# A change to a kernel

A Trainium2 kernel in raw Bass. Each change is traced through the code before it is run; then its result is given, and at the end why.

## The inputs

From the reference program:

~~~python
kernel_name = 'mk_seq_preln_d1_jaxref_r8_f4f777'
_drawn_inputs = setup_inputs
def setup_inputs(seed: int=0):
    np.random.seed(seed)
    _w = jnp.asarray
    def _L0_attn_setup():
        import jax, jax.numpy as jnp
        import numpy as np
        import math
        D = 128
        H = 16
        HEAD_D = D // H
        T = 256
        B = 4
        key = jax.random.key(seed)
        k1, k2, k3 = jax.random.split(key, 3)
        x = jax.random.normal(k1, (B, T, D), dtype=jnp.float32)
        w_attn = jax.random.normal(k2, (D, D + 2 * HEAD_D), dtype=jnp.float32) * (1.0 / math.sqrt(D))
        w_proj = jax.random.normal(k3, (D, D), dtype=jnp.float32) * (1.0 / math.sqrt(D))
        return {'x': x, 'w_attn': w_attn, 'w_proj': w_proj}
    _L0_attn_in = _L0_attn_setup()
    def _L0_ffn_setup():
        import jax, jax.numpy as jnp
        import numpy as np
        DIM = 128
        HEADS = 8
        NUM_EXPERTS = 8192
        NUM_KEYS = 32
        DIM_KEY = 64
        TOPK = 16
        def _rmsnorm(v, g):
            scale = jnp.sqrt(jnp.asarray(v.shape[-1], v.dtype))
            n = jnp.maximum(jnp.linalg.norm(v, axis=-1, keepdims=True), 1e-12)
            return v / n * g * scale
        key = jax.random.key(seed)
        ks = jax.random.split(key, 6)
        B, N = (2, 64)
        x = jax.random.normal(ks[0], (B, N, DIM), dtype=jnp.float32)
        gamma = jnp.ones((DIM,), dtype=jnp.float32)
        wq = jax.random.normal(ks[1], (2 * HEADS * DIM_KEY, DIM), dtype=jnp.float32) * 0.02
        keys = jax.random.normal(ks[2], (HEADS, NUM_KEYS, 2, DIM_KEY), dtype=jnp.float32) * 0.02
        table_down = jax.random.normal(ks[3], (NUM_EXPERTS, DIM), dtype=jnp.float32) * 0.02
        table_up = jax.random.normal(ks[4], (NUM_EXPERTS, DIM), dtype=jnp.float32) * 0.02
        return {'x': x, 'gamma': gamma, 'wq': wq, 'keys': keys, 'table_down': table_down, 'table_up': table_up}
    _L0_ffn_in = _L0_ffn_setup()
    _d = {'L0_attn_x': _L0_attn_in['x'], 'L0_attn_w_attn': _L0_attn_in['w_attn'], 'L0_attn_w_proj': _L0_attn_in['w_proj'], 'L0_ffn_gamma': _L0_ffn_in['gamma'], 'L0_ffn_wq': _L0_ffn_in['wq'], 'L0_ffn_keys': _L0_ffn_in['keys'], 'L0_ffn_table_down': _L0_ffn_in['table_down'], 'L0_ffn_table_up': _L0_ffn_in['table_up']}
    _x0 = _d['L0_attn_x']
    _d['L0_attn_x'] = jax.random.normal(jax.random.fold_in(jax.random.key(seed), 1), (16, 256, 128), dtype=_x0.dtype)
    del _x0
    return _d
def setup_inputs(seed=0):
    import zlib
    import numpy as np
    out = dict(_drawn_inputs(seed))
    spreads = {'L0_ffn_gamma': (1.0, 0.6)}
    factors = {'L0_ffn_wq': 8.0, 'L0_ffn_keys': 8.0, 'L0_ffn_table_down': 8.0, 'L0_ffn_table_up': 8.0}
    for name, (base, spread) in spreads.items():
        noise = np.random.default_rng([zlib.crc32(name.encode()), seed]).standard_normal(out[name].shape)
        drawn = base * np.exp(spread * noise) if base else spread * noise
        out[name] = jnp.asarray(drawn.astype(out[name].dtype))
    for name, factor in factors.items():
        out[name] = (out[name] * factor).astype(out[name].dtype)
    return out
~~~

## The kernel

This version passes the check below. Parts that the changes do not touch are left out, as marked.

~~~python
import concourse.bass as bass
from concourse import mybir
from contextlib import ExitStack
# ... lines 4 to 9 stand in the diff
P = 128
BATCHES, T, D = 16, 256, 128
TILES = T // P
H, HD = 16, 8
FH, KEYS, DK = 8, 32, 64
EXPERTS = KEYS * KEYS
CH = EXPERTS // P
TOPK = 16
LISTS = 2 * FH
LN_EPS = 1e-5
# ... lines 20 to 25 stand in the diff
RANKED = 8
NEAR_BLOCKS = ((0, 2, 1, 7), (2, 2, 1, 4))
FAR_BLOCK = (4, 4, 1, 2)
NEAR = KEYS + sum(na * nb for _, na, _, nb in NEAR_BLOCKS)
PAIRS = NEAR + FAR_BLOCK[1] * FAR_BLOCK[3] + KEYS
RANK_X, RANK_Y = 23, 31
BANK = 512
ATT_STEPS = 12
WIDE_STEPS = 6
BUFS = 3
def later(batch):
    return not isinstance(batch, int) or batch > 0
def held(eng, value):
    return value if isinstance(value, int) else eng.to_reg(value)
def build(nc, x, w_attn, w_proj, gamma, wq, keys, down, up, consts, out):
    ctx = ExitStack()
    with ctx:
        def sb(name, shape, dt=FP32):
            return ctx.enter_context(nc.sbuf_tensor(name, shape, dt))
        raised = {}
        def signal(name, per_batch=1):
            sem = ctx.enter_context(nc.semaphore(name))
            raised[sem] = per_batch
            return sem
        def at(sem, batch, n):
            return batch * raised[sem] + n
        def every(sem, batch):
            return at(sem, batch, raised[sem])
        q_scratch = nc.dram_tensor("q_scratch", (P, 3, T), BF16, kind="Internal").ap()
        SEL = P + 2 * BANK + T
        ident = sb("ident", [P, P])
        cb = sb("cb", [P, SEL], BF16)
        ident_bf = cb[:, 0:P]
        mask_q = cb[:, P:P + BANK].rearrange("p (n k) -> p n k", k=P)
        mask_t = cb[:, P + BANK:P + 2 * BANK].rearrange("p (n k) -> p n k", k=P)
# ... lines 61 to 66 stand in the diff
        wkey = sb("wkey", [P, LISTS * KEYS])
        wdt = sb("wdt", [P, EXPERTS])
        wu = sb("wu", [P, CH, D])
        xin = sb("xin", [P, TILES, D])
        stat1 = sb("stat1", [P, TILES, 6])
        mv1 = sb("mv1", [P, TILES, 2])
        rstd1 = sb("rstd1", [P, TILES])
# ... lines 74 to 109 left out
        unit = sb("unit", [P, 1])
        neg_unit = sb("neg_unit", [P, 1])
        unit_inv = sb("unit_inv", [P, 1])
        pieces = sb("pieces", [P, TILES, FH, 2, 2 * KEYS], FP16)
        pieces_t = sb("pieces_t", [P, TILES, FH, P], FP16)
        ranked = sb("ranked", [P, TILES, FH, RANK_Y + RANKED + 1])
        best = ranked[:, :, :, 0:TOPK]
# ... lines 117 to 120 left out
        cut = sb("cut", [P, TILES, FH])
        shifted = sb("shifted", [P, TILES, FH, TOPK])
        exps = sb("exps", [P, TILES, FH, TOPK])
        total = sb("total", [P, TILES, FH])
        log_total = sb("log_total", [P, TILES, FH])
        neg_lse = sb("neg_lse", [P, TILES, FH])
        prob = sb("prob", [P, TILES * FH, EXPERTS])
        acc = sb("acc", [P, TILES, EXPERTS])
# ... lines 129 to 131 left out
        consts_f, wqs, keyt, wkey_sq, all_ones = [
            prob[:, :, :].rearrange("p a b -> p (a b)")[0:rows, end - width:end] for rows, width, end in (
                (P, SEL + EXPERTS, SEL + EXPERTS), (DK, LISTS * D, 6 * EXPERTS), (DK, LISTS * KEYS, 13 * BANK),
                (P, LISTS * KEYS, 14 * BANK), (P, P, 15 * BANK))]
        score = [ctx.enter_context(nc.psum_tensor(f"score{n}", [P, EXPERTS], FP32)) for n in range(BUFS)]
        att = [score[2][:, n * BANK:(n + 1) * BANK] for n in range(2)]
        misc = [ctx.enter_context(nc.psum_tensor(f"misc{n}", [P, BANK], FP32)) for n in range(2)]
# ... lines 139 to 145 left out
        setup_dve = signal("setup_dve")
# ... lines 147 to 179 left out
        proj_made = signal("proj_made")
        xres_in = signal("xres_in", 16)
        x2_made = signal("x2_made")
        ln2_step = signal("ln2_step", 6)
        scale2_made = signal("scale2_made")
        xn_made = signal("xn_made", 2)
        xn_tp = signal("xn_tp")
# ... lines 187 to 193 stand in the diff
        piece_tp = signal("piece_tp", 2)
        piece_t_made = signal("piece_t_made", 2)
        hidden = signal("hidden", 2)
        act_made = signal("act_made", 2)
        KEY_STEPS = LISTS + FH
        SEARCHES = TILES * LISTS
        SUM_STEPS = len(NEAR_BLOCKS) + 3
        PAIR_STEPS = SUM_STEPS + 3 * FH
        size_made = signal("size_made")
        cut_made = signal("cut_made")
        key_step = signal("key_step", TILES * KEY_STEPS)
# ... lines 205 to 215 stand in the diff
        acc_added = signal("acc_added", TILES * (FH - 1))
        late_added = signal("late_added", FH - 1)
        x2_copied = signal("x2_copied", 16)
        x2_moved = signal("x2_moved", 16)
        xn_kept_in = signal("xn_kept_in", 16)
        acc_tp = signal("acc_tp", 2)
# ... lines 222 to 236 left out
        def _(eng):
            x_v = x.rearrange("b (j p) d -> b p j d", p=P)
            out_v = out.rearrange("b (j p) d -> b p j d", p=P)
            def load_x(b):
                value = held(eng, at(xhat_made, b, 0))
                if later(b):
                    eng.wait_ge(setup_dve, 1)
                    eng.wait_ge(xhat_made, value)
                eng.dma_start(xin[:, :, :], x_v[b]).then_inc(x_in, 16)
            def load_residual(b):
                value = held(eng, at(proj_made, b, 0))
                if later(b):
                    eng.wait_ge(setup_dve, 1)
                    eng.wait_ge(proj_made, value)
                eng.dma_start(xres[:, :, :], x_v[b]).then_inc(xres_in, 16)
            def store_pieces(b):
                value = held(eng, every(qk_high, b))
                read = held(eng, at(stack_in, b, 0))
                eng.wait_ge(qk_high, value)
                eng.wait_ge(qk_middle, value)
                eng.wait_ge(qk_low, value)
# ... lines 258 to 261 left out
            def look_ahead(b):
                used = held(eng, at(max_scores, b, 0))
                stored = held(eng, every(scratch_in, b))
# ... lines 265 to 275 left out
            def stack_pieces(b):
                used = held(eng, at(att_scores, b, 0))
                stored = held(eng, every(scratch_in, b))
# ... lines 279 to 287 left out
            def place_max_row(b):
                value = held(eng, every(max_t_made, b))
                used = held(eng, at(att_scores, b, 0))
                eng.wait_ge(max_t_made, value)
# ... lines 292 to 295 left out
            def age_x2(b):
                copied = held(eng, every(x2_copied, b))
                read = held(eng, at(fin_made, b, 0))
# ... lines 299 to 302 left out
            def copy_x2(b):
                made = held(eng, every(x2_made, b))
                moved = held(eng, at(x2_moved, b, 0))
# ... lines 306 to 309 left out
            def keep_xn(b):
                made = held(eng, every(xn_t_made, b))
                used = held(eng, at(hidden, b, 0))
# ... lines 313 to 316 left out
            def store(b):
                value = held(eng, every(fin_made, b))
                eng.wait_ge(setup_dve, 1)
                eng.wait_ge(fin_made, value)
                eng.dma_start(out_v[b], fin[:, :, :]).then_inc(out_stored, 16)
            def prologue():
# ... lines 323 to 331 left out
                eng.wait_ge(setup_dve, 3)
# ... lines 333 to 368 left out
        def _(eng):
            def make_xhat(b):
# ... lines 371 to 376 left out
                eng.tensor_tensor(xhat[:, :, :], xin[:, :, :], mv1[:, :, 0:1].broadcast_to([P, TILES, D]),
                                  ALU.subtract).then_inc(x_centred, 1)
                eng.wait_ge(rstd1_made, every(rstd1_made, b))
                eng.wait_ge(x_centred, every(x_centred, b))
                eng.tensor_tensor(xhat[:, :, :], xhat[:, :, :], rstd1[:, :].unsqueeze(2).broadcast_to([P, TILES, D]),
                                  ALU.mult).then_inc(xhat_made, 1)
            def qk_low_piece(b):
# ... lines 384 to 388 left out
                eng.tensor_tensor(qk_piece[:, 2, :], qk_rest[:, :], qk_piece[:, 1, :],
                                  ALU.subtract).then_inc(qk_low, 1)
            def make_xn(b):
# ... lines 392 to 398 left out
                value = held(eng, every(scale2_made, b))
                eng.wait_ge(setup_pool, 1)
                eng.wait_ge(scale2_made, value)
                for j in range(TILES):
                    eng.tensor_scalar(xn[:, j, :], x2[:, j, :], mv2[:, j, 0:1], scale2[:, j:j + 1],
                                      ALU.subtract, ALU.mult).then_inc(xn_made, 1)
            def sim_low_piece(b, j):
# ... lines 406 to 409 left out
                eng.tensor_tensor(pieces[:, j, :, 1, :], v, pieces[:, j, :, 0, :],
                                  ALU.subtract).then_inc(sim_low, 1)
            def add_head(b, j, h):
                eng.wait_ge(prob_masked, at(prob_masked, b, j * FH + h + 1))
                if h == 1:
                    if later(b):
                        eng.wait_ge(acc_tp, at(acc_tp, b, 0))
                    so_far = prob[:, j * FH, :]
# ... lines 418 to 420 left out
                eng.tensor_tensor(acc[:, j, :], so_far, prob[:, j * FH + h, :], ALU.add).then_inc(acc_added, 1)
            def prologue():
# ... lines 423 to 434 left out
                eng.wait_ge(unit_step, 3)
                eng.tensor_tensor(unit_inv[:, :], unit[:, :], half_neg[:, 0:1], ALU.pow).then_inc(unit_step, 1)
# ... lines 437 to 462 left out
        def _(eng):
            def xhat_back(b):
# ... lines 465 to 467 left out
                eng.activation(xhat_t[:, :], misc[1][:, 0:T], ACT.Copy).then_inc(xhat_t_made, 1)
            def qk_high_piece(b):
# ... lines 470 to 474 left out
                eng.activation(qk_piece[:, 0, :], misc[1][:, :], ACT.Copy).then_inc(qk_high, 1)
# ... lines 476 to 478 left out
            def v_back(b):
# ... lines 480 to 482 left out
                eng.activation(v_next[:, :, :], misc[0][:, 0:TILES * HD].rearrange("p (j e) -> p j e", e=HD),
                               ACT.Copy).then_inc(v_next_made, 1)
            def copy_v(b):
                if later(b):
                    eng.wait_ge(av_made, at(av_made, b, 0))
                else:
                    eng.wait_ge(setup_pool, 5)
                eng.wait_ge(v_next_made, every(v_next_made, b))
                eng.activation(v_blocks[:, :, :].rearrange("p j (m w) -> p j m w", m=4)[:, :, :, 0:HD],
                               v_next[:, :, :].unsqueeze(2).broadcast_to([P, TILES, 4, HD]),
                               ACT.Copy).then_inc(v_copied, 1)
            def max_scores_back(b, w):
                eng.wait_ge(max_scores, at(max_scores, b, w + 1))
                if w == 0 and later(b):
                    eng.wait_ge(max_step, at(max_step, b, 0))
                src = score[1 + w % 2]
                if w < 2:
                    dst = halves[0][:, 8 * w:8 * w + 8, 0, :]
                    src = src[:, :].rearrange("p (h k) -> p h k", h=8)
                else:
                    dst = late_scores[:, 4 * (w - 2):4 * (w - 1), :].rearrange("p h k -> p (h k)")
                    src = src[:, :]
                eng.activation(dst, src, ACT.Copy).then_inc(max_kept, 1)
            def max_back(b):
# ... lines 507 to 509 left out
                eng.activation(max_t[:, :], misc[0][0:H * TILES, 0:P], ACT.Copy).then_inc(max_t_made, 1)
            def att_exp(b, u):
# ... lines 512 to 518 left out
                eng.activation(dst, att[u % 2][:, :], ACT.Exp, scale=float(HD) ** -0.5).then_inc(att_probs, 1)
            def invert_sums(b):
# ... lines 521 to 523 left out
                eng.activation(y_t[:, :], misc[0][:, T:2 * T], ACT.Ln).then_inc(y_log, 1)
                eng.wait_ge(y_log, every(y_log, b))
                eng.activation(y_t[:, :], y_t[:, :], ACT.Exp, scale=-1.0).then_inc(y_inverse, 1)
            def x2_back(b):
# ... lines 528 to 531 left out
                eng.activation(x2[:, :, :].rearrange("p j d -> p (j d)"), misc[1][:, 0:TILES * D],
                               ACT.Copy).then_inc(x2_made, 1)
            def fin_back(b):
# ... lines 535 to 537 left out
                eng.activation(fin[:, :, :].rearrange("p j d -> p (j d)"), misc[1][:, 0:TILES * D],
                               ACT.Copy).then_inc(fin_made, 1)
            def xn_back(b):
# ... lines 541 to 544 left out
                eng.activation(xn_t[:, :], misc[0][:, 0:T], ACT.Copy).then_inc(xn_t_made, 1)
            def sim_back(b, j):
# ... lines 547 to 550 left out
                eng.activation(sim[:, j, :], misc[1 - j][:, :], ACT.Copy).then_inc(sim_kept, 1)
# ... lines 552 to 557 left out
            def pieces_back(b, j):
# ... lines 559 to 561 left out
                eng.activation(pieces_t[:, j, :, :].rearrange("p h t -> p (h t)"),
                               misc[0][:, :].bitcast(FP16), ACT.Copy).then_inc(piece_t_made, 1)
            def activate(b, j):
                if j == 0:
                    eng.preload_act_table_set("gelu_and_others")
                eng.wait_ge(hidden, at(hidden, b, 2))
                eng.activation(act_t[:, :, j * P:(j + 1) * P], score[j][:, :].rearrange("p (c t) -> p c t", t=P),
                               ACT.Gelu).then_inc(act_made, 1)
                if j == 1:
                    eng.preload_act_table_set("natural_log_exp_and_others")
            def place_tops(b):
# ... lines 573 to 600 stand in the diff
                qk_high_piece(0)
                v_back(0)
                copy_v(0)
                qk_middle_piece(0)
                xhat_back(1)
                for w in range(WIDE_STEPS):
                    max_scores_back(0, w)
# ... lines 608 to 615 left out
                for w in range(2):
                    max_scores_back(1, w)
                x2_back(0)
                for w in range(2, WIDE_STEPS):
                    max_scores_back(1, w)
# ... lines 621 to 625 left out
                copy_v(1)
# ... lines 627 to 630 left out
            def iteration(i, d, f, a, m, p):
# ... lines 632 to 635 left out
                    place_tops(i)
                if a:
                    for u in range(7, ATT_STEPS):
                        att_exp(i + 1, u)
                if d and f:
                    activate(i - 1, 0)
                    activate(i - 1, 1)
# ... lines 643 to 655 stand in the diff
                if f:
# ... lines 657 to 668 stand in the diff
                    activate(i, 0)
# ... lines 670 to 681 stand in the diff
                    sim_back(i + 1, 1)
                if f:
                    pair_probs(i, 0, 3)
                if a:
                    sim_high_piece(i + 1, 0)
                if f:
                    pair_probs(i, 0, 4)
# ... lines 689 to 697 left out
                if p:
                    qk_middle_piece(i + 3)
                if f:
                    pair_probs(i, 0, 7)
                if m:
                    max_back(i + 2)
# ... lines 704 to 709 stand in the diff
                    fin_back(i - 1)
            schedule(eng, prologue, iteration)
        @block.vector
        def _(eng):
            def ln1(b):
                eng.wait_ge(x_in, every(x_in, b))
                for j in range(TILES):
                    eng.bn_stats(stat1[:, j, :], xin[:, j, :]).then_inc(ln1_step, 1)
                value = held(eng, at(ln1_step, b, TILES))
                if later(b):
                    eng.wait_ge(setup_dve, 1)
                eng.wait_ge(ln1_step, value)
# ... lines 722 to 726 left out
                eng.tensor_scalar(ln_tmp[:, :], mv1[:, :, 1], LN_EPS, None, ALU.add).then_inc(ln1_step, 1)
            def qk_remainder(b):
# ... lines 729 to 732 left out
                eng.tensor_tensor(qk_rest[:, :], misc[1][:, :], qk_piece[:, 0, :],
                                  ALU.subtract).then_inc(qk_rest_made, 1)
            def fold_max(b, first, last):
                if first == 0:
                    eng.wait_ge(max_kept, every(max_kept, b))
                    eng.tensor_tensor(halves[0][:, :, 1, :], late_scores[:, :, 0:P], late_scores[:, :, P:T],
                                      ALU.max).then_inc(max_step, 1)
                for n in range(max(first, 1), min(last, 5)):
                    eng.wait_ge(max_step, at(max_step, b, n))
                    wide = halves[n - 1][:, :, :, :].rearrange("p h j k -> p (h j) k")
                    half = wide.shape[2] // 2
                    eng.tensor_tensor(halves[n][:, :, :, :].rearrange("p h j k -> p (h j) k"), wide[:, :, 0:half],
                                      wide[:, :, half:2 * half], ALU.max).then_inc(max_step, 1)
                if last < 6:
                    return
                eng.wait_ge(max_step, at(max_step, b, 5))
                if later(b):
                    eng.wait_ge(max_tp, at(max_tp, b, 0))
                eng.tensor_reduce(neg_max[:, :, :], halves[4][:, :, :, :], AX.X, ALU.max,
                                  negate=True).then_inc(max_step, 1)
            def make_y(b):
                eng.wait_ge(av_made, every(av_made, b))
                eng.wait_ge(y_inverse, every(y_inverse, b))
                eng.tensor_tensor(y_t[:, :], misc[0][:, 0:T], y_t[:, :], ALU.mult).then_inc(y_t_made, 1)
            def norm_x2(b):
                eng.wait_ge(x2_made, every(x2_made, b))
                if later(b):
                    eng.wait_ge(scale2_made, at(scale2_made, b, 0))
                    eng.wait_ge(xn_made, at(xn_made, b, 0))
                for j in range(TILES):
                    eng.bn_stats(stat2[:, j, :], x2[:, j, :]).then_inc(ln2_step, 1)
                value = held(eng, at(ln2_step, b, TILES))
                eng.wait_ge(setup_dve, 1)
                eng.wait_ge(ln2_step, value)
                for j in range(TILES):
                    eng.bn_aggr(mv2[:, j, :], stat2[:, j, :]).then_inc(ln2_step, 1)
                eng.wait_ge(ln2_step, at(ln2_step, b, 2 * TILES))
                eng.tensor_scalar(bounded[:, :], mv2[:, :, 1], LN_EPS, 1e-24 / D, ALU.add,
                                  ALU.mult).then_inc(ln2_step, 1)
                eng.wait_ge(ln2_step, at(ln2_step, b, 2 * TILES + 1))
                eng.tensor_tensor(bounded[:, :], mv2[:, :, 1], bounded[:, :], ALU.max).then_inc(ln2_step, 1)
            def select_keys(b):
                for j in range(TILES):
                    value = held(eng, at(sim_kept, b, j + 1))
                    eng.wait_ge(setup_dve, 1)
                    eng.wait_ge(sim_kept, value)
# ... lines 779 to 782 left out
                for j in range(TILES):
                    value = held(eng, at(key_step, b, j * LISTS + FH))
                    eng.wait_ge(setup_dve, 1)
                    eng.wait_ge(key_step, value)
# ... lines 787 to 790 left out
            def sum_pairs(b, j):
# ... lines 792 to 794 left out
                tops = misc[1][:, j * P:(j + 1) * P].rearrange("p (h k) -> p h k", k=2 * RANKED)
                first_x, tops_y = tops[:, :, 0:1], tops[:, :, RANKED:2 * RANKED]
                xs = sim[:, j, :].rearrange("p (h a k) -> p h a k", a=2, k=KEYS)[:, :, 0, :]
                eng.tensor_tensor(near[:, :, 0:KEYS], xs, tops_y[:, :, 0:1].broadcast_to([P, FH, KEYS]),
                                  ALU.add).then_inc(pair_step, 1)
                def block(whole, col, a0, na, b0, nb):
                    dst = whole[:, :, col:col + na * nb].rearrange("p h (a b) -> p h a b", b=nb)
                    xs = tops_x[:, :, a0:a0 + na].unsqueeze(3).broadcast_to([P, FH, na, nb])
                    ys = tops_y[:, :, b0:b0 + nb].unsqueeze(2).broadcast_to([P, FH, na, nb])
                    eng.tensor_tensor(dst, xs, ys, ALU.add).then_inc(pair_step, 1)
                    return col + na * nb
# ... lines 806 to 811 stand in the diff
            def select_pairs(b, j):
                n = j * PAIR_STEPS
                value = held(eng, at(pair_step, b, n + len(NEAR_BLOCKS) + 1))
                eng.wait_ge(setup_dve, 1)
                eng.wait_ge(pair_step, value)
                n += SUM_STEPS
                for h in range(FH):
                    eng.max(best[:, j, h, 0:8], near[:, h, :]).then_inc(pair_step, 1)
                for half in range(2):
                    value = held(eng, at(pair_step, b, n + (half + 1) * FH // 2))
                    eng.wait_ge(setup_dve, 1)
                    eng.wait_ge(pair_step, value)
                    for h in range(half * FH // 2, (half + 1) * FH // 2):
                        eng.match_replace(cand[:, h, 0:NEAR], best[:, j, h, 0:8], near[:, h, :],
                                          LOWEST).then_inc(pair_step, 1)
                n += FH
                for half in range(2):
                    value = held(eng, at(pair_step, b, n + (half + 1) * FH // 2))
                    eng.wait_ge(setup_dve, 1)
# ... lines 831 to 845 stand in the diff
                                  apply_absolute_value=True).then_inc(size_made, 1)
            def place_cut(b):
                value = held(eng, every(size_made, b))
                eng.wait_ge(setup_dve, 1)
# ... lines 850 to 868 stand in the diff
            def add_late_head(h):
                g = FH + h
                eng.wait_ge(prob_masked, at(prob_masked, BATCHES - 1, g + 1))
                if h == 1:
                    eng.wait_ge(acc_tp, at(acc_tp, BATCHES - 1, 0))
                else:
                    eng.wait_ge(late_added, h - 1)
                so_far = prob[:, FH, :] if h == 1 else acc[:, 1, :]
                eng.tensor_tensor(acc[:, 1, :], so_far, prob[:, g, :], ALU.add).then_inc(late_added, 1)
            def gate(b, j):
# ... lines 879 to 883 left out
                eng.tensor_tensor(gated_t[:, :, toks], score[j][:, :].rearrange("p (c t) -> p c t", t=P),
                                  act_t[:, :, toks], ALU.mult).then_inc(gated, 1)
            def prologue():
# ... lines 887 to 892 left out
                eng.tensor_copy(cb[:, :], consts_f[:, 0:SEL]).then_inc(setup_dve, 1)
                eng.tensor_copy(ident_h[:, :], consts_f[:, 0:P]).then_inc(setup_dve, 1)
                eng.tensor_copy(sel[:, :], consts_f[:, SEL:SEL + EXPERTS]).then_inc(setup_dve, 1)
# ... lines 896 to 898 left out
                fold_max(0, 0, 6)
                ln1(2)
                eng.wait_ge(wkey_made, 1)
                eng.tensor_scalar(wkey[:, :], score[0][:, BANK:2 * BANK], gam[:, 0:1], None,
                                  ALU.mult).then_inc(wkey_read, 1)
                eng.wait_ge(wkey_read, 1)
                eng.tensor_tensor(wkey_sq[:, :], wkey[:, :], wkey[:, :], ALU.mult).then_inc(unit_step, 1)
                eng.wait_ge(weights_in, 6 * 16)
                eng.tensor_scalar(wdt[:, :], wdt[:, :], gam[:, 0:1], None, ALU.mult).then_inc(setup_done, 1)
                eng.wait_ge(norms_made, 1)
                eng.tensor_reduce(unit[:, :], score[0][:, 0:BANK], AX.X, ALU.max).then_inc(unit_step, 1)
                eng.wait_ge(unit_step, 2)
# ... lines 911 to 919 stand in the diff
                fold_max(1, 0, 6)
                qk_remainder(2)
            def iteration(i, d, f, a, m, p):
                if f:
# ... lines 924 to 964 stand in the diff
                    mask(i, 0, 4)
                    mask(i, 0, 5)
                if p:
                    qk_remainder(i + 3)
                if f:
                    mask(i, 0, 6)
# ... lines 971 to 981 left out
        def _(eng):
            def fold_keys():
                eng.wait_ge(weights_in, 6 * 16)
                for l in range(LISTS):
                    ins = eng.matmul(score[0][:, BANK + l * KEYS:BANK + (l + 1) * KEYS], wqs[:, l * D:(l + 1) * D],
                                     keyt[:, l * KEYS:(l + 1) * KEYS], start=True, stop=True)
                ins.then_inc(wkey_made, 1)
            def two_transposes(bank, src, sig):
                for j in range(TILES):
                    ins = eng.transpose(bank[:, j * P:(j + 1) * P], src[:, j, :], ident[:, :])
                ins.then_inc(sig, 1)
            def xhat_transpose(b, reader, of_batch):
                eng.wait_ge(xhat_made, every(xhat_made, b))
                eng.wait_ge(reader, every(reader, of_batch))
                two_transposes(misc[1], xhat, xhat_tp)
            def project_qkv(b, reader, of_batch):
                eng.wait_ge(xhat_t_made, every(xhat_t_made, b))
                eng.wait_ge(reader, every(reader, of_batch))
                eng.matmul(misc[1][:, 0:T], wa[:, 0:D], xhat_t[:, :], start=True, stop=True)
                eng.matmul(misc[1][:, T:2 * T], wa[:, 2 * HD:D + 2 * HD], xhat_t[:, :],
                           start=True, stop=True).then_inc(qk_made, 1)
                for j in range(TILES):
                    ins = eng.matmul(misc[0][:, j * HD:(j + 1) * HD], xhat_t[:, j * P:(j + 1) * P],
                                     wa[:, D + HD:D + 2 * HD], start=True, stop=True)
                ins.then_inc(v_made, 1)
            def scores_for_max(b, w, d=False):
# ... lines 1008 to 1016 left out
                for u in (2 * w, 2 * w + 1):
                    bank = score[1 + w % 2][:, (u % 2) * BANK:(u % 2 + 1) * BANK]
# ... lines 1019 to 1023 left out
                    ins = eng.matmul(late, ident_bf, mask_q[:, 0:nh, :], start=False, stop=True)
                ins.then_inc(max_scores, 1)
            def max_transpose(b, reader, of_batch):
                eng.wait_ge(max_step, every(max_step, b))
                eng.wait_ge(reader, every(reader, of_batch))
                eng.transpose(misc[0][0:H * TILES, 0:P], neg_max[:, :, :].rearrange("p h j -> p (h j)"),
# ... lines 1030 to 1050 left out
            def weigh_values(b, j, reader, of_batch):
# ... lines 1052 to 1057 left out
                for m in range(4):
                    for n in range(2):
                        for g in range(4):
                            block = (one_blocks[:, :] if n else v_blocks[:, j, :])[:, 32 * m:32 * m + 32]
                            rows = misc[0][32 * g:32 * g + 32, n * T:(n + 1) * T]
                            if j == 0:
                                eng.matmul(rows, block, probs0[:, 4 * g + m, :], start=m + n == 0, stop=False)
                            else:
                                ins = eng.matmul(rows[:, P:T], block, probs1[:, 4 * g + m, :], start=False,
                                                 stop=m + n == 4)
                if j == 1:
                    ins.then_inc(av_made, 1)
            def project_y(b, reader, of_batch):
                eng.wait_ge(y_t_made, every(y_t_made, b))
                eng.wait_ge(reader, every(reader, of_batch))
                for j in range(TILES):
                    eng.matmul(misc[1][:, j * D:(j + 1) * D], y_t[:, j * P:(j + 1) * P], wp[:, :],
                               start=j == 0, stop=False)
                eng.wait_ge(xres_in, every(xres_in, b))
                for j in range(TILES):
                    ins = eng.matmul(misc[1][:, j * D:(j + 1) * D], ident[:, :], xres[:, j, :],
                                     start=False, stop=j == TILES - 1)
                ins.then_inc(proj_made, 1)
            def xn_transpose(b, reader, of_batch):
                eng.wait_ge(xn_made, every(xn_made, b))
                eng.wait_ge(reader, every(reader, of_batch))
                two_transposes(misc[0], xn, xn_tp)
            def key_scores(b, j, reader, of_batch):
                eng.wait_ge(reader, every(reader, of_batch))
                eng.wait_ge(xn_t_made, every(xn_t_made, b))
                eng.matmul(misc[1 - j][:, :], xn_t[:, j * P:(j + 1) * P], wkey[:, :],
                           start=True, stop=True).then_inc(sim_made, 1)
            def hidden_units(b, j, chunks, source):
# ... lines 1091 to 1096 left out
                for c in chunks:
                    ins = eng.matmul(score[j][:, c * P:(c + 1) * P], wdt[:, c * P:(c + 1) * P],
                                     source[:, j * P:(j + 1) * P], start=True, stop=True)
                if chunks[-1] == CH - 1:
                    ins.then_inc(hidden, 1)
            def piece_transposes(b, j, reader, value):
                eng.wait_ge(sim_kept, every(sim_kept, b))
                eng.wait_ge(reader, value)
                eng.wait_ge(sim_low, at(sim_low, b, j + 1))
                dst = misc[0][:, :].bitcast(FP16)
                for h in range(FH):
                    ins = eng.transpose(dst[:, h * P:(h + 1) * P],
                                        pieces[:, j, h, :, :].rearrange("p s k -> p (s k)"), ident_h[:, :])
                ins.then_inc(piece_tp, 1)
            def pair_scores(b, j, h, a, m):
# ... lines 1112 to 1117 stand in the diff
                    if later(b):
                        eng.wait_ge(gated, at(gated, b - 1, g + 1))
                    elif g == 1:
                        eng.wait_ge(max_kept, at(max_kept, b + 2, WIDE_STEPS - 1))
                elif g == 2 and m:
                    eng.wait_ge(max_kept, every(max_kept, b + 2))
                elif g == 2 and a:
                    eng.wait_ge(att_probs, every(att_probs, b + 1))
                elif g == 2:
                    eng.wait_ge(prob_masked, at(prob_masked, b - 1, TILES * FH - 1))
                else:
# ... lines 1129 to 1135 stand in the diff
                eng.wait_ge(prob_masked, every(prob_masked, b))
                eng.wait_ge(act_made, at(act_made, b, j + 1))
                if j == 1 and m:
                    eng.wait_ge(max_kept, at(max_kept, b + 3, WIDE_STEPS - 1))
                if j == 1 and isinstance(b, int) and b == BATCHES - 1:
                    eng.wait_ge(late_added, FH - 1)
                else:
                    eng.wait_ge(acc_added, at(acc_added, b, (FH - 1) * (j + 1)))
                for c in range(CH):
                    ins = eng.transpose(score[j][:, c * P:(c + 1) * P], acc[:, j, c * P:(c + 1) * P], ident[:, :])
                ins.then_inc(acc_tp, 1)
            def expert_output(b, j, chunks, reader, of_batch):
# ... lines 1148 to 1150 left out
                for c in chunks:
                    eng.matmul(misc[1][:, j * D:(j + 1) * D], gated_t[:, c, j * P:(j + 1) * P],
                               wu[:, c, :], start=c + j == 0, stop=False)
                if chunks[-1] == CH - 1:
# ... lines 1155 to 1160 left out
                    eng.matmul(misc[1][:, j * D:(j + 1) * D], ident[:, :], residual[:, j, :],
                               start=False, stop=j == TILES - 1).then_inc(down_made, 1)
            def keep_busy(bank, count):
                for _ in range(count):
                    eng.matmul(bank[:, 0:T], ident_h[:, :], sel[:, 0:T], start=True, stop=True)
            def prologue():
# ... lines 1167 to 1171 left out
                eng.wait_ge(setup_dve, 3)
                keep_busy(score[1], 40)
# ... lines 1174 to 1178 left out
                keep_busy(score[1], 16)
                eng.wait_ge(unit_step, 1)
                eng.matmul(score[0][:, 0:BANK], all_ones[:, :], wkey_sq[:, :], start=True,
# ... lines 1182 to 1199 left out
            def iteration(i, d, f, a, m, p):
# ... lines 1201 to 1226 left out
                if a:
                    if f:
                        eng.wait_ge(pair_step, at(pair_step, i, PAIR_STEPS + SUM_STEPS))
# ... lines 1230 to 1269 left out
                if p:
                    eng.wait_ge(v_next_made, every(v_next_made, i + 3))
                    keep_busy(misc[0], 2)
                if f:
                    pair_scores(i, 0, 7, a, m)
                if p:
                    keep_busy(misc[0], 2)
# ... lines 1277 to 1297 left out
                if f:
                    for h in range(4, FH):
                        pair_scores(i, 1, h, a, m)
                        if m:
                            keep_busy(misc[0], 4)
            schedule(eng, prologue, iteration)
def constants():
# ... lines 1305 to 1309 left out
    pair = np.arange(EXPERTS)
# ... lines 1311 to 1313 left out
def kernel(L0_attn_x, L0_attn_w_attn, L0_attn_w_proj, L0_ffn_gamma, L0_ffn_wq, L0_ffn_keys,
# ... lines 1315 to 1318 left out
    arrays = {
# ... lines 1320 to 1325 left out
        "down": np.asarray(L0_ffn_table_down)[:EXPERTS].T,
        "up": np.asarray(L0_ffn_table_up)[:EXPERTS],
# ... lines 1328 to 1337 left out
~~~

## The check

Each version is built for the chip and then run in the instruction-level simulator with its race detector on. The run must end, and the outputs must be finite and agree with the reference within bounds. A version can fail by a data race, a semaphore race, a deadlock, NaN or inf, wrong values, a read of memory that it has not written, or a refusal by the build. The simulator fills memory that was never written with NaN and refuses most reads of bytes that still belong to an earlier tile.

## Change 1, to the kernel above

~~~diff
--- before.py
+++ after.py
@@ -4,6 +4,7 @@
 FP32 = mybir.dt.float32
 BF16 = mybir.dt.bfloat16
 FP16 = mybir.dt.float16
+INT32 = mybir.dt.int32
 ALU = mybir.AluOpType
 ACT = mybir.ActivationFunctionType
 AX = mybir.AxisListType
@@ -20,6 +21,7 @@
 MASKED = -float(2 ** 100)
 LOWEST = -3.0e38
 SIM_PEAK = float(2 ** 15)
+EXPONENT = 0x7f800000
 Q_PIECE = (0, 0, 0, 1, 1, 2)
 K_PIECE = (0, 1, 2, 0, 1, 0)
 STACK = len(Q_PIECE) * HD
@@ -61,6 +63,7 @@
         ones_row = cb[0:1, P + 2 * BANK:SEL]
         ident_h = sb("ident_h", [P, P], FP16)
         sel = sb("sel", [P, EXPERTS], FP16)
+        sel_unit = sb("sel_unit", [P, EXPERTS], BF16)
         wa = sb("wa", [P, D + 2 * HD])
         wp = sb("wp", [P, D])
         gam = sb("gam", [P, 1])
@@ -187,7 +190,9 @@
         xn_t_made = signal("xn_t_made")
         sim_made = signal("sim_made", 2)
         sim_kept = signal("sim_kept", 2)
-        unit_step = signal("unit_step", 6)
+        unit_step = signal("unit_step", 9)
+        sel_made = signal("sel_made")
+        cut_scaled = signal("cut_scaled")
         norms_made = signal("norms_made")
         sim_high = signal("sim_high", 2)
         sim_low = signal("sim_low", 2)
@@ -205,11 +210,11 @@
         top_placed = signal("top_placed")
         first_placed = signal("first_placed")
         pair_step = signal("pair_step", TILES * PAIR_STEPS)
-        shifted_made = signal("shifted_made", 2)
-        exps_made = signal("exps_made", 2)
-        total_made = signal("total_made", 2)
-        log_made = signal("log_made", 2)
-        lse_step = signal("lse_step", 2)
+        shifted_made = signal("shifted_made")
+        exps_made = signal("exps_made")
+        total_made = signal("total_made")
+        log_made = signal("log_made")
+        lse_step = signal("lse_step")
         scores_made = signal("scores_made", TILES * FH)
         prob_made = signal("prob_made", TILES * FH)
         prob_masked = signal("prob_masked", TILES * FH)
@@ -573,28 +578,28 @@
                 eng.wait_ge(key_step, at(key_step, b, SEARCHES))
                 eng.activation(misc[1][:, 0:TILES * P].rearrange("p (j h k) -> p j h k", j=TILES, h=FH),
                                ranked[:, :, :, RANK_X:RANK_Y + RANKED], ACT.Copy).then_inc(top_placed, 1)
-            def best_exp(b, j):
-                eng.wait_ge(shifted_made, at(shifted_made, b, j + 1))
+            def best_exp(b):
+                eng.wait_ge(shifted_made, every(shifted_made, b))
                 if not later(b):
-                    eng.wait_ge(unit_step, 6)
-                eng.activation(exps[:, j, :, :].rearrange("p h k -> p (h k)"),
-                               shifted[:, j, :, :].rearrange("p h k -> p (h k)"), ACT.Exp,
+                    eng.wait_ge(unit_step, 9)
+                eng.activation(exps[:, :, :, :].rearrange("p j h k -> p (j h k)"),
+                               shifted[:, :, :, :].rearrange("p j h k -> p (j h k)"), ACT.Exp,
                                scale=unit[:, :]).then_inc(exps_made, 1)
-            def log_sum(b, j):
-                eng.wait_ge(total_made, at(total_made, b, j + 1))
-                eng.activation(log_total[:, j, :], total[:, j, :], ACT.Ln).then_inc(log_made, 1)
+            def log_sum(b):
+                eng.wait_ge(total_made, every(total_made, b))
+                eng.activation(log_total[:, :, :], total[:, :, :], ACT.Ln).then_inc(log_made, 1)
             def pair_probs(b, j, h):
                 g = j * FH + h
-                if h == 0:
-                    eng.wait_ge(lse_step, at(lse_step, b, j + 1))
+                if g == 0:
+                    eng.wait_ge(lse_step, every(lse_step, b))
                 eng.wait_ge(scores_made, at(scores_made, b, g + 1))
                 if later(b):
                     eng.wait_ge(acc_added, at(acc_added, b - 1, j * (FH - 1) + max(h, 1)))
                 elif g == 0:
                     eng.wait_ge(setup_dve, 3)
                     eng.wait_ge(norms_made, 1)
-                eng.activation(prob[:, g, :], score[g % BUFS][:, :], ACT.Exp, bias=neg_lse[:, j, h:h + 1],
-                               scale=unit[:, :]).then_inc(prob_made, 1)
+                eng.activation(prob[:, g, :], score[g % BUFS][:, :], ACT.Exp,
+                               bias=neg_lse[:, j, h:h + 1]).then_inc(prob_made, 1)
             def prologue():
                 eng.preload_act_table_set("natural_log_exp_and_others")
                 xhat_back(0)
@@ -643,13 +648,12 @@
                 if a:
                     invert_sums(i + 1)
                 if m:
-                    copy_v(i + 2)
                     max_scores_back(i + 2, 0)
                     max_scores_back(i + 2, 1)
-                if f:
-                    best_exp(i, 0)
+                    max_scores_back(i + 2, 2)
+                if f:
+                    best_exp(i)
                 if m:
-                    max_scores_back(i + 2, 2)
                     max_scores_back(i + 2, 3)
                 if a:
                     x2_back(i + 1)
@@ -657,12 +661,10 @@
                     pieces_back(i, 0)
                 if m:
                     max_scores_back(i + 2, 4)
-                if f:
-                    log_sum(i, 0)
-                if m:
                     max_scores_back(i + 2, 5)
                 if f:
                     pieces_back(i, 1)
+                    log_sum(i)
                 if a:
                     xn_back(i + 1)
                 if f and not a:
@@ -670,12 +672,10 @@
                     activate(i, 1)
                 if f:
                     pair_probs(i, 0, 0)
-                    best_exp(i, 1)
                 if p:
                     xhat_back(i + 3)
                 if f:
                     pair_probs(i, 0, 1)
-                    log_sum(i, 1)
                     pair_probs(i, 0, 2)
                 if a:
                     sim_back(i + 1, 0)
@@ -704,6 +704,8 @@
                 if f:
                     for h in range(FH):
                         pair_probs(i, 1, h)
+                        if m and h == 0:
+                            copy_v(i + 2)
                         if d and h == 5:
                             fin_back(i - 1)
                 elif d:
@@ -806,6 +808,8 @@
                 col = KEYS
                 for shape in NEAR_BLOCKS:
                     col = block(near, col, *shape)
+                if j == 1:
+                    eng.wait_ge(pair_step, at(pair_step, b, PAIR_STEPS))
                 col = block(cand, col, *FAR_BLOCK)
                 eng.tensor_tensor(cand[:, :, col:PAIRS], left[:, j, :, :], first_x.broadcast_to([P, FH, KEYS]),
                                   ALU.add).then_inc(pair_step, 1)
@@ -831,15 +835,13 @@
                     eng.wait_ge(pair_step, value)
                     for h in range(half * FH // 2, (half + 1) * FH // 2):
                         eng.max(best[:, j, h, 8:16], cand[:, h, :]).then_inc(pair_step, 1)
-            def shift_best(b, j):
-                eng.wait_ge(pair_step, at(pair_step, b, (j + 1) * PAIR_STEPS))
-                first = best[:, j, :, 0:1]
-                if j == 0:
-                    first = misc[1][:, TILES * P:TILES * P + FH].unsqueeze(2)
-                    eng.tensor_copy(first, best[:, j, :, 0:1]).then_inc(first_placed, 1)
-                    eng.wait_ge(first_placed, every(first_placed, b))
-                eng.tensor_tensor(shifted[:, j, :, :], best[:, j, :, :], first.broadcast_to([P, FH, TOPK]),
-                                  ALU.subtract).then_inc(shifted_made, 1)
+            def shift_best(b):
+                firsts = misc[1][:, TILES * P:TILES * P + TILES * FH].rearrange("p (j h k) -> p j h k", j=TILES, k=1)
+                eng.wait_ge(pair_step, every(pair_step, b))
+                eng.tensor_copy(firsts, best[:, :, :, 0:1]).then_inc(first_placed, 1)
+                eng.wait_ge(first_placed, every(first_placed, b))
+                eng.tensor_tensor(shifted[:, :, :, :], best[:, :, :, :],
+                                  firsts.broadcast_to([P, TILES, FH, TOPK]), ALU.subtract).then_inc(shifted_made, 1)
             def bound_sizes(b):
                 ends = ranked[:, :, :, TOPK - 1:RANK_Y + RANKED:RANKED]
                 eng.tensor_reduce(size[:, :, :], ends, AX.X, ALU.add,
@@ -850,19 +852,24 @@
                 eng.wait_ge(size_made, value)
                 eng.scalar_tensor_tensor(cut[:, :, :], size[:, :, :], -1.5 * float(2 ** -21), best[:, :, :, TOPK - 1],
                                          ALU.mult, ALU.add).then_inc(cut_made, 1)
-            def sum_best(b, j):
-                eng.wait_ge(exps_made, at(exps_made, b, j + 1))
-                eng.tensor_reduce(total[:, j, :], exps[:, j, :, :], AX.X, ALU.add).then_inc(total_made, 1)
-            def log_sum_exp(b, j):
+            def scale_cut(b):
+                value = held(eng, every(cut_made, b))
+                eng.wait_ge(setup_dve, 1)
+                eng.wait_ge(cut_made, value)
+                eng.tensor_scalar(cut[:, :, :], cut[:, :, :], unit[:, :], None, ALU.mult).then_inc(cut_scaled, 1)
+            def sum_best(b):
+                eng.wait_ge(exps_made, every(exps_made, b))
+                eng.tensor_reduce(total[:, :, :], exps[:, :, :, :], AX.X, ALU.add).then_inc(total_made, 1)
+            def log_sum_exp(b):
                 if later(b):
                     eng.wait_ge(prob_made, at(prob_made, b, 0))
-                eng.wait_ge(log_made, at(log_made, b, j + 1))
-                eng.scalar_tensor_tensor(neg_lse[:, j, :], best[:, j, :, 0], neg_unit[:, :],
-                                         log_total[:, j, :], ALU.mult, ALU.subtract).then_inc(lse_step, 1)
+                eng.wait_ge(log_made, every(log_made, b))
+                eng.scalar_tensor_tensor(neg_lse[:, :, :], best[:, :, :, 0], neg_unit[:, :],
+                                         log_total[:, :, :], ALU.mult, ALU.subtract).then_inc(lse_step, 1)
             def mask(b, j, h):
                 g = j * FH + h
                 if g == 0:
-                    eng.wait_ge(cut_made, every(cut_made, b))
+                    eng.wait_ge(cut_scaled, every(cut_scaled, b))
                 eng.wait_ge(prob_made, at(prob_made, b, g + 1))
                 eng.scalar_tensor_tensor(prob[:, g, :], score[g % BUFS][:, :], cut[:, j, h:h + 1], prob[:, g, :],
                                          ALU.is_ge, ALU.mult).then_inc(prob_masked, 1)
@@ -911,9 +918,18 @@
                 eng.tensor_scalar(unit[:, :], unit[:, :], 1e-30, D / SIM_PEAK ** 2, ALU.max,
                                   ALU.mult).then_inc(unit_step, 1)
                 eng.wait_ge(unit_step, 4)
+                eng.tensor_scalar(unit_inv[:, :].bitcast(INT32), unit_inv[:, :].bitcast(INT32), EXPONENT, None,
+                                  ALU.bitwise_and).then_inc(unit_step, 1)
+                eng.wait_ge(unit_step, 5)
                 eng.tensor_scalar(wkey[:, :], wkey[:, :], unit_inv[:, :], None, ALU.mult).then_inc(setup_done, 1)
                 eng.reciprocal(unit[:, :], unit_inv[:, :]).then_inc(unit_step, 1)
-                eng.wait_ge(unit_step, 5)
+                eng.wait_ge(unit_step, 6)
+                eng.tensor_scalar(unit[:, :], unit[:, :], 1.0 + 2.0 ** -12, None, ALU.mult).then_inc(unit_step, 1)
+                eng.wait_ge(unit_step, 7)
+                eng.tensor_scalar(unit[:, :].bitcast(INT32), unit[:, :].bitcast(INT32), EXPONENT, None,
+                                  ALU.bitwise_and).then_inc(unit_step, 1)
+                eng.wait_ge(unit_step, 8)
+                eng.tensor_scalar(sel_unit[:, :], sel[:, :], unit[:, :], None, ALU.mult).then_inc(sel_made, 1)
                 eng.tensor_scalar(neg_unit[:, :], unit[:, :], -1.0, None, ALU.mult).then_inc(unit_step, 1)
                 make_y(0)
                 norm_x2(0)
@@ -924,41 +940,38 @@
                     select_keys(i)
                     sum_pairs(i, 0)
                     select_pairs(i, 0)
-                    shift_best(i, 0)
                     sum_pairs(i, 1)
                     select_pairs(i, 1)
+                    shift_best(i)
                 if a:
                     make_y(i + 1)
                 if d:
                     gate(i - 1, 0)
-                if a:
-                    norm_x2(i + 1)
                 if p:
                     ln1(i + 3)
-                if f:
-                    sum_best(i, 0)
+                if a:
+                    norm_x2(i + 1)
+                if f:
+                    bound_sizes(i)
+                    sum_best(i)
                 if d:
                     gate(i - 1, 1)
-                if f:
-                    shift_best(i, 1)
-                    log_sum_exp(i, 0)
                 if m:
-                    fold_max(i + 2, 0, 3)
-                if f:
-                    bound_sizes(i)
+                    fold_max(i + 2, 0, 1)
+                if f:
+                    log_sum_exp(i)
                 if m:
-                    fold_max(i + 2, 3, 4)
-                if f:
-                    sum_best(i, 1)
-                if m:
-                    fold_max(i + 2, 4, 5)
+                    fold_max(i + 2, 1, 2)
                 if f:
                     place_cut(i)
                 if m:
-                    fold_max(i + 2, 5, 6)
+                    fold_max(i + 2, 2, 4)
+                if f:
+                    scale_cut(i)
+                if m:
+                    fold_max(i + 2, 4, 6)
                 if f:
                     mask(i, 0, 0)
-                    log_sum_exp(i, 1)
                     mask(i, 0, 1)
                     mask(i, 0, 2)
                     mask(i, 0, 3)
@@ -1112,6 +1125,8 @@
                 g = j * FH + h
                 if h == 0:
                     eng.wait_ge(piece_t_made, at(piece_t_made, b, j + 1))
+                    if not later(b):
+                        eng.wait_ge(sel_made, 1)
                 if g < 2 and not a:
                     eng.wait_ge(act_made, at(act_made, b, g + 1))
                 elif g < 2:
@@ -1129,7 +1144,7 @@
                     eng.wait_ge(prob_masked, at(prob_masked, b, g - 2))
                 for half in range(2):
                     cols = slice(half * BANK, (half + 1) * BANK)
-                    ins = eng.matmul(score[g % BUFS][:, cols], pieces_t[:, j, h, :], sel[:, cols],
+                    ins = eng.matmul(score[g % BUFS][:, cols], pieces_t[:, j, h, :], sel_unit[:, cols],
                                      start=True, stop=True)
                 ins.then_inc(scores_made, 1)
             def acc_transposes(b, j, m=False):
~~~

### Trace

**Step 1. The hunks, in order.**
- Constants: adds `INT32` and `EXPONENT = 0x7f800000`.
- SBUF: adds `sel_unit` [128, 1024] BF16, 2 KiB per partition.
- Semaphores: `unit_step` goes from 6 to 9. `sel_made` and `cut_scaled` are new. Five softmax semaphores drop from 2 to 1 per batch.
- ScalarE helpers: `best_exp` and `log_sum` cover both tiles. `pair_probs` loses `scale=unit`.
- ScalarE iteration: `max_scores_back(i+2, 2)` moves ahead of `best_exp`. `log_sum` runs once. `copy_v(i + 2)` moves from the front to after `pair_probs(i, 1, 0)`.
- VectorE helpers: `sum_pairs` gains a `pair_step` wait at j == 1. `shift_best` handles both tiles through `misc[1]` columns 256 to 271. `scale_cut` is new. `sum_best` and `log_sum_exp` merge tiles, and `mask` waits on `cut_scaled`.
- VectorE prologue: two exponent masks and `sel_unit`.
- VectorE iteration: reordered.
- TensorE: `pair_scores` waits on `sel_made` and streams `sel_unit`.

**Step 2. `unit_step` count.** `wkey_sq` gives 1, the reduce 2, the bounded scale 3, and the GpSimd pow 4. The mask on `unit_inv` gives 5, the reciprocal 6, the multiply by 1 + 2^-12 7, the mask on `unit` 8, and `neg_unit` 9. Each wait of 4 to 8 stands before the reader of that value. `best_exp` waits 9 for batch 0. The total equals the declared 9.

**Step 3. Arithmetic of the masks.** Keeping only exponent bits rounds `unit_inv` down to a power of two. `unit` becomes its exact inverse, since the small multiplier lifts a reciprocal that falls just short. The Trainium skill's page on DVE scalar operands and raw-bit mode says bitwise operations are exact and an immediate is a raw 32-bit pattern, so the constant suits an int32 view. How the builder encodes a Python int here is not printed.

**Step 4. Is `sel` ready for `sel_unit`?** `sel` is the third `setup_dve` copy. VectorE waits on `norms_made`, whose matmul TensorE issues after `eng.wait_ge(setup_dve, 3)`. The increment itself lies in left-out lines, but its name and its wait agree. The first `pair_scores` waits on `sel_made`. A 0/1 selector times a power of two is exact in BF16. The matmul pairs an FP16 operand with a BF16 one; the Trainium skill does not say whether that mix is refused.

**Step 5. Scale consistency.** Scores now carry `unit`, so `Exp` without scale and with `bias=neg_lse` gives the former exponent. `cut` is multiplied by the same power of two, and the mask waits `cut_scaled`. `neg_lse` still uses unscaled `best` times `neg_unit`. The algebra agrees.

**Step 6. `cand` and `near` at j = 1.** The removed `shift_best(i, 0)` held the wait `(j + 1) * PAIR_STEPS`. The new wait at `PAIR_STEPS`, which is 5 + 24 = 29, stands directly before `block(cand, ...)`. `near` is rewritten earlier, but `select_pairs` already waited for all eight `match_replace` reads before its last maxima. Both reuses are covered.

**Step 7. `misc[1]` columns 256 to 271.** `firsts` has shape [128, 2, 8, 1]; the copy waits for every `pair_step` and the subtraction waits `first_placed`. Could TensorE overwrite the bank first? `project_y(i+1)` waits `y_t_made`, and `make_y(i+1)` follows `shift_best(i)` on VectorE, which is a strict FIFO engine. Without the `a` phase, `expert_output(i-1)` depends on a `gate` issued later still. The printed lines show no earlier writer.

**Step 8. Merged softmax and its neighbours.** `best_exp(i)` needs `shift_best(i)`, which stands before `make_y(i+1)`. `invert_sums(i+1)` stands before `best_exp` on ScalarE, so `make_y` is not held up by it. `sum_best`, `log_sum` and `log_sum_exp` then follow in dependency order. `gate(i-1, 1)` needs `max_scores_back(i+2, 4)` through `acc_transposes`; that ScalarE step needs only `best_exp` and items already issued. No cycle appears here.

**Step 9. `copy_v` moved late. Does `v_next` still hold batch i + 2?** `v_back(b)` writes `v_next[:, :, :]`, one buffer with no batch index. `copy_v(b)` reads that same buffer.

TensorE has, under `p`, `eng.wait_ge(v_next_made, every(v_next_made, i + 3))`, followed by `pair_scores(i, 0, 7, a, m)`. `pair_probs(i, 0, 7)` on ScalarE waits `scores_made` at 8 for this batch. Therefore `v_back(i + 3)` must stand ahead of `pair_probs(i, 0, 7)` on ScalarE, or the passing kernel would itself lock up. It also stands after `xhat_back(i + 3)`, since V comes from `xhat_t`.

The old `copy_v(i + 2)` stood near the front, ahead of `v_back(i + 3)`. The new one stands after `pair_probs(i, 1, 0)`, behind it. The order is inverted.

**Step 10. Iteration 0 by hand.** The prologue copies batches 0 and 1, so `v_copied` is 2, and `v_next` holds batch 2. ScalarE then reaches `v_back(3)` before `copy_v(2)`. There are two possibilities.
- If `v_back` guards its buffer with a wait that batch 2 has been copied (`v_copied` at 3), the only instruction that raises it stands later in the same in-order queue. ScalarE stops. TensorE then stops on `v_next_made` at 4 and VectorE starves on `prob_made`.
- If there is no guard, `copy_v(2)` waits `v_next_made` at 3, already met, and copies batch 3's values into the blocks for batch 2.

**Step 11. Which of the two.** The three lines at the head of `v_back` are left out. They have room for a wait on `v_made` and a guarded wait on `v_copied` for later batches. This kernel does guard reuse on one engine: the new wait before `cand` in step 6 is of that kind. So an explicit guard is likely though unseen. A middle trip repeats the inversion.

**Step 12. Remaining places.** `ln1(i+3)` ahead of `norm_x2(i+1)` waits on its DMA and earlier normalisation. `scale_cut` waits `cut_made` before its in-place multiply.

**Step 13. Weighing.** The inverted order of `v_back(i+3)` and `copy_v(i+2)` is certain from the first trip and cannot leave correct results. With the expected reuse guard it is a hang, met before any output can be compared. Without the guard it would be wrong values, or an under-ordered read of `v_next`. The forecast is a deadlock in iteration 0.

Verdict before the run: it deadlocks (chance of passing: 5 in 100).

### Result

The version deadlocked.

~~~text
DeadlockException: Deadlock detected!
simulate(): machine quiescent with 20 timeline(s) still parked — deadlock:
  Core 0: ACT waits for an instruction of its own.
  The program has branches, so an instruction said to be still to come may never run.
  Core 0: ACT is stuck at I-1003 (Activation, kernel.py:488): v_copied (Sem136) is 2 and must be >= 3. ACT I-1022 (Activation, kernel.py:496) would add 1, but comes 11
~~~

## Trying a fix

Step 10's guarded branch: `v_back(3)`, I-1003, waits for `v_copied` >= 3 while it is 2; the missing increment is I-1022, the moved `copy_v(2)`, later on ACT. The message is cut after "comes 11". `copy_v(i + 2)` must precede `xhat_back(i + 3)`, which feeds V.

~~~diff
--- before.py
+++ after.py
@@ -673,4 +673,6 @@
                 if f:
                     pair_probs(i, 0, 0)
+                if m:
+                    copy_v(i + 2)
                 if p:
                     xhat_back(i + 3)
@@ -705,6 +707,4 @@
                     for h in range(FH):
                         pair_probs(i, 1, h)
-                        if m and h == 0:
-                            copy_v(i + 2)
                         if d and h == 5:
                             fin_back(i - 1)
~~~

`v_back(3)` needs V from `xhat_t`, so it follows `xhat_back(3)`; `copy_v(2)` now precedes both and raises `v_copied` to 3. Its own waits are met by then: `x2_back(1)` earlier on ACT needs the attention output that `av_made` counts, and `v_next` holds batch 2. Counts and space stay the same. The remaining risk is a fault that the hang hid: values of the masked scale, or the new use of `misc[1]`. Chance of passing: 82 in 100.

The patched version passed the check.

The run confirms that the earlier copy ends the hang and that results agree; the patched version was not run on a chip. The patch cures the fault, giving up part of the late placement. "must precede `xhat_back(i + 3)`" is too strong: preceding `v_back(i + 3)` suffices, and the old place after `invert_sums(i + 1)` would also do. The forecast's reliance on `x2_back(1)` guesses at its left-out waits.

## Why change 1 failed

A wait whose only missing increment comes later on the same in-order queue can never be met; the message says so in "waits for an instruction of its own". The kernel before the change had the same guard, but issued the copy at the front of the iteration. The Trainium skill's PSUM page calls the ScalarE queue strict FIFO, and its page on debugging hangs lists unsatisfiable semaphore waits as a cause, so a chip would hang too (not run).

The trace in hindsight. Steps 9 and 10 decided it. Step 11 rested on left-out lines: the guard in `v_back` was inferred, and the result settles that it exists.

Step 8 is incomplete in "needs only `best_exp` and items already issued", since it does not name those items. `x2_back(i+1)` and `pieces_back(i, 0)` also stand between `best_exp(i)` and `max_scores_back(i+2, 4)` on ScalarE. `make_y(i+1)`, on which `x2_back` relies, precedes `gate(i-1, 1)` on VectorE, and the patched version keeps this order and passes, so the step's conclusion survives.

The patched version keeps the BF16 `sel_unit`, the exponent masks and the shared `misc[1]` columns, so the check accepts what steps 3, 4 and 7 left open.

To carry over. When a change moves the read of a single buffer later on an in-order queue, find the next write to that buffer on the same queue: if the write waits for the read's semaphore, directly or through another engine, and now comes first, the engine waits for itself.
